# A change to a kernel

A Trainium2 kernel in raw Bass. Each change is traced through the code before it is run; then its result is given, and at the end why.

## The inputs

From the reference program:

~~~python
kernel_name = 'mk_xattn_ffn_d1_seqx_r4_7d5f06'
~~~

The reference program's inputs, by name, type and shape:

~~~text
x: float32 [32, 256, 256]
ctx_1024: float32 [32, 256, 256]
mask_BxS2_bf0: bool [32, 256]
L0_xattn_Wq: float32 [256, 1024]
L0_xattn_Wk: float32 [256, 1024]
L0_xattn_Wv: float32 [256, 1024]
L0_xattn_Wo: float32 [1024, 256]
L0_xattn_bo: float32 [256]
L0_ffn_router_w: float32 [32, 256]
L0_ffn_router_b: float32 [32]
L0_ffn_weights1: float32 [32, 256, 64]
L0_ffn_bias1: float32 [32, 64]
L0_ffn_weights2: float32 [32, 64, 256]
L0_ffn_bias2: float32 [32, 256]
~~~

## The kernel

This version passes the check below. Parts that the changes do not touch are left out, as marked.

~~~python
import numpy as np
import concourse.bass as bass
import concourse.mybir as mybir
F32 = mybir.dt.float32
F32R = mybir.dt.float32r
BF16 = mybir.dt.bfloat16
I32 = mybir.dt.int32
U32 = mybir.dt.uint32
U8 = mybir.dt.uint8
ALU = mybir.AluOpType
ACT = mybir.ActivationFunctionType
AX = mybir.AxisListType
B, N, D, H, DH = 32, 256, 256, 16, 64
INNER = H * DH
E, FH_ = 32, 64
PAIRS = H // 2
STEPS = B * PAIRS
TOK = B * N
PAGE = 128
PAGES = (TOK - (E - 1) + PAGE - 1) // PAGE + (E - 1)
ROW = 260
C_MEAN, C_RSTD, C_ID, C_EXP = 256, 257, 258, 259
GRP = 5
NRT, NFW, NFX, NFO = 24, 3, 4, 8
NFH = 3
NGRP = PAGES // GRP
ROUND = 1.5 * 2.0 ** 23 * PAGE
WARM = 15
PG = 15
FLT_MAX = float(np.finfo(np.float32).max)
EPS = 1e-5
ITEMS = [("v", 1, 0), ("xT", 0, 1), ("v", 2, 0), ("v", 3, 0), None, ("v", 0, 1), ("x2T", 0, -1), None]
AHEAD = 3
SPLIT_ROWS = B - 2
K_LG = 15
SLOTS = 4
NXR = 3
FIRST, LAST = -13, STEPS + 20
def later(b):
    return 5 if b < SPLIT_ROWS - 1 else 2 if b < SPLIT_ROWS else 0
def items_of(i):
    row, k = i // PAIRS, i % PAIRS
    out = []
    if 0 <= i + AHEAD < STEPS:
        out.append(("qk", (i + AHEAD) // PAIRS, (i + AHEAD) % PAIRS))
    if i == -1:
        out.append(("v", 0, 0))
    elif ITEMS[k] and i != -3:
        kind, idx, ahead = ITEMS[k]
        out.append((kind, row + ahead, idx))
    out += [("lg", b, 0) for b in range(B) if i == PAIRS * b + K_LG + later(b)]
    return [it for it in out if 0 <= it[1] < B]
def attention_ffn_kernel(nc, x, ctx, mask, wq, wk, wv, wo, bo, rwt, rb, w1, w2, b1, out):
    from contextlib import ExitStack
# ... lines 55 to 57 left out
    order = [it for i in range(FIRST, LAST) for it in items_of(i)]
    seq = {it: n for n, it in enumerate(order)}
    with ExitStack() as c:
        def sb(name, shape, dt=F32):
            return c.enter_context(nc.sbuf_tensor(name, shape, dt))
        def sem(name):
            return c.enter_context(nc.semaphore(name))
        pages = nc.dram_tensor("pages", [PAGES * PAGE, ROW], F32, kind="Internal").ap()
        pages_g = pages.rearrange("(g p) c -> p g c", p=128)
        with nc.sbuf_tensor("wqkv", [128, 6, 2, INNER], F32R) as WW:
            W = {n: [WW[:, 2 * k + part, :, :] for part in range(2)] for k, n in enumerate("qkv")}
        EW = sb("ew", [128, E, 2 * FH_ + D])
        WO = (sb("woh", [128, PAIRS, D], F32R), sb("wol", [128, PAIRS, D], F32R))
        RWT = sb("rwt", [128, 2, E])
        RB = sb("rb", [128, 2, E])
        BO = sb("bo", [128, 2, D])
# ... lines 74 to 81 left out
        X = sb("x", [128, 2, 2, D])
        CT = sb("ct", [128, 2, 2, N])
        XBO = sb("xbo", [128, 2, 2, D])
        XH = sb("xh", [128, 2, D])
        XT = (sb("xth", [128, 2, 2, N], F32R), sb("xtl", [128, 2, 2, N], F32R))
        CTT = (sb("ctth", [128, 2, 2, N], F32R), sb("cttl", [128, 2, 2, N], F32R))
        QK = sb("qk", [128, SLOTS, 4, N], F32R)
        QK2 = sb("qk2", [128, SLOTS, 2, 2, N], F32R)
        KD = sb("kd", [128, SLOTS, 2, N], F32R)
        V = sb("v", [128, 2, 2, INNER])
        PBT = sb("pbt", [128, 2, 2, 2, 386])
        PB, PT = PBT[:, 0, :, :, :], PBT[:, 1, :, :, :]
        OT = (sb("oth", [128, 2, N], F32R), sb("otl", [128, 2, N], F32R))
        MK = sb("mk", [128, 2, N], U8)
        MF = sb("mf", [128, N])
        MN = sb("mn", [128, N])
        M = sb("m", [128, 2, 384])
        DG = sb("dg", [128, 2, 128])
# ... lines 100 to 102 left out
        st2, ve2 = sb("st2", [128, 2, 6]), sb("ve2", [128, 2])
        nm, sm, rc = (sb(n, [128, 2, 4]) for n in ("nm", "sm", "rc"))
        sd = sb("sd", [128, 2, 2])
        XR = sb("xr", [128, NXR, 2, ROW])
        XX = sb("xx", [128, 2, 2, D])
        XH2, X2T = XX[:, 0, :, :], XX[:, 1, :, :]
        LG = sb("lg", [128, 2, E])
        LS = sb("ls", [128, 2, E])
        X2P = sb("x2p", [128, 3, 2, N], BF16)
        RWP = sb("rwp", [128, 2, 3, E], BF16)
        rw_rest = sb("rwrest", [128, 2, E])
        mx8 = sb("mx8", [128, 2, 8])
        ix8 = sb("ix8", [128, 2, 8], U32)
        ixf = sb("ixf", [128, 2])
        OH = sb("oh", [128, 2, E], BF16)
        RK = sb("rk", [128, 2, E])
        cnt = sb("cnt", [128, 2, E])
        lim, off = sb("lim", [128, E]), sb("off", [128, E])
        incl = sb("incl", [128, 2, E])
        pg_d, need_t, lo, pg_nl, pg_D, pg_nD = (sb(n, [128, E]) for n in ("pgd", "need", "lo", "pgnl", "pgD", "pgnD"))
        pg_g, pg_gd, pg_a0, pg_a, pg_s = (sb(n, [128, 2, E]) for n in ("pgg", "pggd", "pga0", "pga", "pgs"))
        adr = sb("adr", [128, 2])
        adri = sb("adri", [128, 2, 2], I32)
        v_flat = V[:, :, :, :].rearrange("p a t n -> p (a t n)")
        pbt_flat = PBT[:, :, :, :, :].rearrange("p k a h n -> p (k a h n)")
        ct_flat = CT[:, :, :, :].rearrange("p a c n -> p (a c n)")
        x_flat = X[:, :, :, :].rearrange("p a t d -> p (a t d)")
        xbo_flat = XBO[:, :, :, :].rearrange("p a t d -> p (a t d)")
        xr_flat = XR[:, :, :, :].rearrange("p a t c -> p (a t c)")
        xx_flat = XX[:, :, :, :].rearrange("p a t d -> p (a t d)")
        def parts(a, n, count, at=0):
            return [a[:, at + j * n:at + (j + 1) * n] for j in range(count)]
        RT = parts(v_flat, ROW, 15) + parts(pbt_flat, ROW, NRT - 15)
        FX = parts(xx_flat, D, 4)
        FXT, FHT = parts(x_flat, D, 2), parts(x_flat, 128, NFH, 2 * D)
        FW = parts(xr_flat, 2 * FH_, NFW)
        B1 = xbo_flat[:, 0:E]
        FO = [MF[:, :], MN[:, :], DG[:, :, :].rearrange("p j n -> p (j n)")] + parts(M[:, :, :].rearrange("p j n -> p (j n)"), D, 3) + parts(XH[:, :, :].rearrange("p t d -> p (t d)"), D, 2)
        PIECES = [("q", 0, 128), ("k", 0, 128), ("q", 128, 512), ("k", 128, 512), ("v", 0, 512), ("q", 512, 1024), ("k", 512, 1024),
                  ("v", 512, 1024), ("o", 0, 4), ("o", 4, 8)]
        STG = [v_flat[:, 0:256], v_flat[:, 256:512], v_flat[:, 512:1280], v_flat[:, 1280:2048], pbt_flat[:, 0:1024], xr_flat[:, 0:1024],
               xx_flat[:, :], pbt_flat[:, 1544:2568], v_flat[:, 2048:3072], v_flat[:, 3072:4096]]
        def piece(k, part):
            n, c0, c1 = PIECES[k]
            if n == "o":
                return STG[k].rearrange("p (c n) -> p c n", n=D), WO[part][:, c0:c1, :]
            return STG[k].rearrange("p (c n) -> p c n", c=2), W[n][part][:, :, c0:c1]
        PS = c.enter_context(nc.psum_tensor("ps", [128, 8, 512], F32))
        B_S, B_PT, B_O, B_WO, B_IT = 0, 2, 4, 5, 6
        B_H, B_Y = 2, 4
        SCORES = ((B_S + 1, 0, 1, 1), (B_S, 0, 0, 0), (B_S, 128, 1, 0), (B_S, N, 0, 1))
        RKP = PS[:, B_O, 320:320 + 3 * E]
        l_w = [sem(f"l_w{k}") for k in range(len(PIECES))]
        l_qk = [sem(f"l_qk{j}") for j in range(SLOTS)]
        l_c = [sem(f"l_c{j}") for j in range(5)]
        l_x, l_ct, l_mk = ([sem(f"{n}{j}") for j in range(2)] for n in ("l_x", "l_ct", "l_mk"))
        l_pre = sem("l_pre")
        w_lo = [sem(f"w_lo{k}") for k in range(len(PIECES))]
        p_s, p_it, p_pt, p_pv, p_wo, p_rk = (sem(n) for n in ("p_s", "p_it", "p_pt", "p_pv", "p_wo", "p_rk"))
        a_w, a_ex, a_pt, a_oh, a_xt, a_ct, a_qk, a_v, a_x2t = (
            sem(n) for n in ("a_w", "a_ex", "a_pt", "a_oh", "a_xt", "a_ct", "a_qk", "a_v", "a_x2t"))
        (v_c, v_mx, v_rc, v_pn, v_ol, v_xt, v_st, v_xh, v_dg, v_x2, v_s2, v_xh2, v_lg, v_oh, v_cn, v_pg, v_ad, v_t, v_ql, v_fx, v_m8, v_mi, v_ex, v_ls) = (
            sem(n) for n in ("v_c", "v_mx", "v_rc", "v_pn", "v_ol", "v_xt", "v_st", "v_xh", "v_dg", "v_x2", "v_s2", "v_xh2",
                             "v_lg", "v_oh", "v_cn", "v_pg", "v_ad", "v_t", "v_ql", "v_fx", "v_m8", "v_mi", "v_ex", "v_ls"))
        g_c, g_rs, g_xb, g_m, g_r2, g_id, g_t, g_kd, g_ct, g_rw, g_p = (
            sem(n) for n in ("g_c", "g_rs", "g_xb", "g_m", "g_r2", "g_id", "g_t", "g_kd", "g_ct", "g_rw", "g_p"))
        g_sc = [[sem(f"g_sc{j}{t}") for t in range(2)] for j in range(NXR)]
        f_rt = [sem(f"f_rt{j}") for j in range(NRT)]
        f_w = [sem(f"f_w{j}") for j in range(3)]
        f_o = [sem(f"f_o{j}") for j in range(NFO)]
        fv_x, fp_t, fa_t, fa_w, fp_h, fa_h, fp_y, fv_o, fv_1 = (
            sem(n) for n in ("fv_x", "fp_t", "fa_t", "fa_w", "fp_h", "fa_h", "fp_y", "fv_o", "fv_1"))
        def waiter(eng):
            seen = {}
            def need(s, n):
                if n > seen.get(s.name, 0):
                    seen[s.name] = n
                    eng.wait_ge(s, n)
            return need
        def evacuated(n):
            if n < 0:
                return []
            kind, b, idx = order[n]
            return {"xT": [(a_xt, b + 1), (v_xt, b + 1)], "qk": [(a_qk, PAIRS * b + idx + 1), (v_ql, PAIRS * b + idx + 1)], "v": [(a_v, 4 * b + idx + 1)],
                    "x2T": [(a_x2t, b + 1)], "lg": [(v_lg, b + 1)]}[kind]
        def flat(a):
            return a.rearrange("p c n -> p (c n)")
        def bank_of(it):
            return B_IT + seq[it] % 2
        def step_of(b, k):
            return PAIRS * b + k + (later(b) if k >= K_LG else 0)
        def jobs(i, k):
            for b in range(B):
                if step_of(b, k) == i:
                    return b
        SPLITS = {-8: (0, 1), -7: (2,), -6: (3,), -2: (4,), -1: (5, 6), 0: (7,), 2: (8,), 4: (9,)}
        DVE_SPLITS = 5
        K_ST1, K_RS1, K_XH = -11, -9, -8
        K_LOAD, K_CT, K_M, K_DG, K_XB = -16, -8, -6, -1, -3
        K_X2, K_RS2, K_XH2, K_RK, K_PG, K_ADDR = 11, 11, 13, 18, 19, 22
        K_SPLIT = 16
        def split_low(eng, need, k):
            need(a_w, k + 1)
            src, hi = piece(k, 0)
            eng.tensor_tensor(piece(k, 1)[1], src, hi.bitcast(F32), ALU.subtract).then_inc(w_lo[k], 1)
        def expert_of(eng, need, j):
            need(f_rt[j % NRT], 16 * (j // NRT + 1))
            return eng.value_load(RT[j % NRT][0:1, C_EXP:C_EXP + 1].bitcast(I32), min_val=0, max_val=E - 1)
        block = c.enter_context(nc.Block())
        @block.sync
        def _(sp):
            need = waiter(sp)
            def load_x(b):
                if b >= 2:
                    need(v_xh, 2 * (b - 1))
                    need(g_xb, b - 1)
                sp.dma_start(X[:, b % 2, :, :], x_v[b]).then_inc(l_x[b % 2], 16)
            def load_context(b):
                if b >= 2:
                    need(g_ct, b - 1)
                sp.dma_start(CT[:, b % 2, :, :], c_v[b]).then_inc(l_ct[b % 2], 16)
            def load_mask(b):
                if b >= 2:
                    need(g_m, 4 * (b - 1))
                sp.dma_start(MK[:, b % 2, :], mask[b].partition_broadcast(128)).then_inc(l_mk[b % 2], 16)
            def load(b):
                load_x(b)
                load_context(b)
                if b >= 2:
                    load_mask(b)
            def spread(i):
                j = i % SLOTS
                need(g_kd, 1)
                need(v_ql, i + 1)
                need(p_s, 2 * (i - SLOTS + 1))
                for h in range(2):
                    own, other = slice(64 * h, 64 * h + 64), slice(64 - 64 * h, 128 - 64 * h)
                    sp.dma_start(QK2[own, j, h, :, :].bitcast(F32), QK[own, j, 0:2, :].bitcast(F32)).then_inc(l_qk[j], 16)
                    sp.dma_start(QK2[other, j, h, :, :].bitcast(F32), QK[own, j, 0:4:3, :].bitcast(F32)).then_inc(l_qk[j], 16)
                    sp.dma_start(KD[own, j, :, 128 * h:128 * h + 128].bitcast(F32), QK[own, j, 1:4:2, 0:128].bitcast(F32)).then_inc(l_qk[j], 16)
            def weights(k):
                n, c0, c1 = PIECES[k]
                src = {"q": wq, "k": wk, "v": wv, "o": wo}[n].rearrange("(c p) n -> p c n", p=128)
                sp.dma_start(piece(k, 0)[0], src[:, c0:c1, :] if n == "o" else src[:, :, c0:c1]).then_inc(l_w[k], 16)
            def constants():
                sp.dma_start(RWT[:, :, :], rwt.rearrange("(c p) e -> p c e", p=128)).then_inc(l_c[2], 16)
                sp.dma_start(RB[:, 0, :], rb.partition_broadcast(128)).then_inc(l_c[3], 16)
                sp.dma_start(RB[:, 1, :], rb.partition_broadcast(128)).then_inc(l_c[4], 16)
            load(0)
            for k in range(2):
                weights(k)
            load_mask(0)
            for k in range(2, 5):
                weights(k)
            load_x(1)
            sp.dma_start(BO[:, 0, :], bo.partition_broadcast(128)).then_inc(l_c[0], 16)
            sp.dma_start(BO[:, 1, :], bo.partition_broadcast(128)).then_inc(l_c[1], 16)
            weights(5)
            weights(6)
            load_context(1)
            weights(7)
            between = {0: (lambda: load_mask(1),), 1: (lambda: weights(8),), 2: (constants,), 3: (lambda: weights(9),)}
            need(g_c, 2)
            for i in range(FIRST, LAST):
                if 0 <= i + AHEAD < STEPS:
                    spread(i + AHEAD)
                    for load_next in between.get(i + AHEAD, ()):
                        load_next()
                b = jobs(i, K_LOAD)
                if b is not None and b >= 2:
                    load(b)
                g = i - 2
                if 0 <= g < NGRP:
                    sp.dma_start(pages_g[:, GRP * g:GRP * g + GRP, :],
                                 pre[:, :].unsqueeze(1).to_broadcast([128, GRP, ROW])).then_inc(l_pre, 16)
            need(p_it, max(seq[("qk", B - 1, PAIRS - 1)], seq[("v", B - 1, 3)]) + 1)
            sp.dma_start(EW[:, :, 0:2 * FH_], w1).then_inc(f_w[0], 16)
            sp.dma_start(EW[0:FH_ + 1, :, 2 * FH_:], w2).then_inc(f_w[1], 16)
            need(v_x2, B)
            sp.dma_start(B1[0:FH_, :], b1).then_inc(f_w[2], 16)
            for j in range(NXR):
                for t in range(2):
                    need(g_sc[j][t], 16 * len(range(j, B, NXR)))
            need(p_pv, STEPS)
            for j in range(PAGES):
                if j >= NRT:
                    need(fv_o, j - NRT + 1)
                    need(f_o[(j - NRT) % NFO], 16 * ((j - NRT) // NFO + 1))
                sp.dma_start(RT[j % NRT], pages[j * PAGE:j * PAGE + PAGE, :]).then_inc(f_rt[j % NRT], 16)
            for j in range(NFO):
                need(f_o[j], 16 * len(range(j, PAGES, NFO)))
        @block.tensor
        def _(pe):
            need = waiter(pe)
            need(v_c, 1)
            for _ in range(WARM):
                pe.matmul(PS[:, B_S, :], ones[:, :], ones[:, :].unsqueeze(1).to_broadcast([128, 4, 128]), start=True, stop=True)
            need(g_c, 13)
            def product(dst, stat, mov, first, last):
                (sh, sl), (mh, ml) = stat, mov
                pe.matmul(dst, sh, mh, start=first, stop=False)
                pe.matmul(dst, sh, ml, start=False, stop=False)
                return pe.matmul(dst, sl, mh, start=False, stop=last)
            def item(it):
                kind, b, idx = it
                n = seq[it]
                j = b % 2
                bank = PS[:, bank_of(it), :]
# ... lines 311 to 318 left out
                elif kind == "qk":
                    for k in (0, 1) if idx == 0 else (2, 3) if idx < 4 else (5, 6):
                        need(w_lo[k], 1)
                    need(g_ct, b + 1)
                    cols = slice(idx * 128, idx * 128 + 128)
                    for half, w, a in ((1, "k", CTT), (0, "q", XT)):
                        if w == "q":
                            need(a_xt, b + 1)
                        for n, (part, lo) in enumerate(((0, 0), (1, 0), (0, 1))):
                            if w == "q" and lo:
                                need(v_xt, b + 1)
                            for ch in range(2):
                                ins = pe.matmul(bank[:, half * N:half * N + N], W[w][part][:, ch, cols], a[lo][:, j, ch, :],
                                                start=n == 0 and ch == 0, stop=n == 2 and ch == 1)
                elif kind == "v":
                    t, half = idx % 2, idx // 2
                    need(w_lo[4 if half == 0 else 7], 1)
                    need(g_ct, b + 1)
                    for ch in range(2):
                        ins = product(bank, [a[:, j, ch, t * 128:t * 128 + 128] for a in CTT],
                                      [w[:, ch, half * 512:half * 512 + 512] for w in W["v"]], ch == 0, ch == 1)
                elif kind == "x2T":
                    need(v_xh2, 2 * (b + 1))
                    for ch in range(2):
                        for t in range(2):
                            ins = pe.transpose(bank[:, ch * 256 + t * 128:ch * 256 + t * 128 + 128],
                                               XH2[:, t, ch * 128:ch * 128 + 128], ident[:, :])
                elif kind == "lg" and b < SPLIT_ROWS:
                    need(g_rw, 5)
                    need(g_p, 5 * (b + 1))
                    for t in range(2):
                        for ch in range(2):
                            for part in range(3):
                                n = E * (3 - part)
                                ins = pe.matmul(bank[:, t * 3 * E:t * 3 * E + n], X2P[:, part, ch, t * 128:t * 128 + 128],
                                                RWP[:, ch, 0:3 - part, :].rearrange("p c e -> p (c e)"),
                                                start=ch == 0 and part == 0, stop=ch == 1 and part == 2, skip_group_check=True)
                elif kind == "lg":
                    need(l_c[2], 16)
                    need(a_x2t, b + 1)
                    for t in range(2):
                        for ch in range(2):
                            ins = pe.matmul(bank[:, t * E:t * E + E], X2T[:, ch, t * 128:t * 128 + 128], RWT[:, ch, :],
                                            start=ch == 0, stop=ch == 1)
                ins.then_inc(p_it, 1)
            def scores(i):
                j = i % SLOTS
                need(l_qk[j], 96 * (i // SLOTS + 1))
                need(v_mx, 4 * i)
                def second(h, dst):
                    r = slice(64 * h, 64 * h + 64)
                    pe.matmul(dst, QK2[:, j, h, 0, 128:N], QK2[:, j, h, 1, :], start=True, stop=False)
                    return pe.matmul(dst, QK[r, j, 2, 128:N], QK[r, j, 1, :], start=False, stop=True)
                second(1, PS[:, B_S + 1, 0:N]).then_inc(p_s, 1)
                for n, (q, k) in enumerate(((0, 0), (0, 1), (2, 0))):
                    pe.matmul(PS[:, B_S, 0:N], QK[:, j, q, 0:128], KD[:, j, k, :], start=n == 0, stop=n == 2)
                second(0, PS[:, B_S, N:2 * N]).then_inc(p_s, 1)
            def transposes(i):
                for h in range(2):
                    need(v_pn, 4 * i + 3 + h)
                    need(a_pt, 2 * (i - 1) + h + 1)
                    for k in range(3):
                        ins = pe.transpose(PS[:, B_PT + h, k * 128 + k // 2:k * 128 + k // 2 + 128],
                                           PB[:, i % 2, h, k * 128:k * 128 + 128], ident[:, :])
                    ins.then_inc(p_pt, 1)
            def ranks_of(b):
                i = min(step_of(b, K_RK) - 2, STEPS)
                need(v_oh, 2 * (b + 1))
                need(a_oh, i)
                need(v_ol, i)
                pe.matmul(RKP[:, 0:E], tri[:, :], OH[:, 0, :], start=True, stop=True)
                pe.matmul(RKP[:, E:2 * E], tri[:, :], OH[:, 1, :], start=True, stop=False)
                pe.matmul(RKP[:, E:2 * E], ones[:, :], OH[:, 0, :], start=False, stop=True)
                pe.matmul(RKP[:, 2 * E:3 * E], ones[:, :], OH[:, 0, :], start=True, stop=False)
                pe.matmul(RKP[:, 2 * E:3 * E], ones[:, :], OH[:, 1, :], start=False, stop=True).then_inc(p_rk, 1)
            def values(i):
                b, p = divmod(i, PAIRS)
                j = b % 2
                need(a_oh, i)
# ... lines 398 to 400 left out
                need(v_c, 5)
                need(a_v, 4 * b + (2 if p < 4 else 4))
                for k in range(2):
                    for h in range(2):
# ... lines 405 to 408 left out
            def project(i):
                b, p = divmod(i, PAIRS)
                need(w_lo[8 + p // 4], 1)
                need(a_oh, i + 1)
# ... lines 413 to 415 left out
                for t in range(2):
                    (oh, ol), (wh, wl) = [a[:, i % 2, t * 128:t * 128 + 128] for a in OT], [w[:, p, :] for w in WO]
                    dst = PS[:, B_WO, t * D:t * D + D]
                    pe.matmul(dst, oh, wh, start=p == 0 and t == 0, stop=False, skip_group_check=True)
                    pe.matmul(dst, oh, wl, start=False, stop=False, skip_group_check=True)
                    ins = pe.matmul(dst, ol, wh, start=False, stop=p == PAIRS - 1, skip_group_check=True)
                ins.then_inc(p_wo, 1)
            def keep_warm(n):
                need(v_mx, 4 * STEPS)
                for _ in range(n):
                    pe.matmul(PS[:, B_S, :], XT[0][:, 0, 0, 0:128], XT[0][:, 0, :, :], start=True, stop=True)
# ... lines 427 to 449 left out
            def f_transposes(j):
                need(fv_x, j + 1)
                if j < 2:
                    need(v_mx, 4 * STEPS)
                need(fa_t, j - 1)
                for ch in range(2):
                    ins = pe.transpose(PS[:, j % 2, ch * 128:ch * 128 + 128], FX[j % NFX][:, ch * 128:ch * 128 + 128], ident[:, :])
                ins.then_inc(fp_t, 1)
            experts = {}
            def f_hidden(j):
                need(fa_t, j + 1)
                need(fa_w, j + 1)
                need(fa_h, j - 1)
                for ch in range(2):
                    ins = pe.matmul(PS[0:FH_, B_H + j % 2, 0:128], FW[j % NFW][:, ch * FH_:ch * FH_ + FH_],
                                    FXT[j % 2][:, ch * 128:ch * 128 + 128], start=ch == 0, stop=ch == 1)
                ins.then_inc(fp_h, 1)
            def f_out(j):
                need(f_w[1], 16)
                need(fa_h, j + 1)
                need(fv_o, j - 1)
                pe.matmul(PS[:, B_Y + j % 2, 0:D], FHT[j % NFH][0:FH_ + 1, :],
                          EW[0:FH_ + 1, bass.ds(experts[j], 1), 2 * FH_:].rearrange("p e n -> p (e n)"), start=True, stop=True).then_inc(fp_y, 1)
# ... lines 473 to 478 left out
            for j in range(PAGES + 2):
                if j < PAGES:
                    experts[j] = expert_of(pe, need, j)
                for k, job in enumerate((f_transposes, f_hidden, f_out)):
                    if 0 <= j - k < PAGES:
                        job(j - k)
        @block.scalar
        def _(act):
            need = waiter(act)
            def split(k):
                need(l_w[k], 16)
                src, hi = piece(k, 0)
                act.copy(hi, src).then_inc(a_w, 1)
            def evacuate(it):
                kind, b, idx = it
                if kind == "lg":
                    return
                j = b % 2
                bank = PS[:, bank_of(it), :]
                need(p_it, seq[it] + 1)
                if kind == "xT":
                    act.copy(XT[0][:, j, :, :].rearrange("p c n -> p (c n)"), bank).then_inc(a_xt, 1)
                elif kind == "qk":
                    i = PAIRS * b + idx
                    need(p_s, 2 * (i - SLOTS + 1))
                    act.copy(QK[:, i % SLOTS, 0:2, :].rearrange("p s n -> p (s n)"), bank).then_inc(a_qk, 1)
                elif kind == "v":
                    for k in range(4) if b == 0 else (8, 9):
                        need(w_lo[k], 1)
                    t, half = idx % 2, idx // 2
                    act.copy(V[:, j, t, half * 512:half * 512 + 512], bank).then_inc(a_v, 1)
                else:
                    need(g_p, 5 * min(b, SPLIT_ROWS))
                    act.copy(X2T[:, :, :].rearrange("p c n -> p (c n)"), bank).then_inc(a_x2t, 1)
            def context_high(b):
                need(l_ct[b % 2], 16 * (b // 2 + 1))
                if b >= 2:
                    need(p_it, max(seq[("qk", b - 2, PAIRS - 1)], seq[("v", b - 2, 3)]) + 1)
                act.copy(flat(CTT[0][:, b % 2, :, :]), flat(CT[:, b % 2, :, :])).then_inc(a_ct, 1)
            for i in range(FIRST, LAST):
                its = items_of(i)
                for k in SPLITS.get(i, ()):
                    split(k)
                if i == 0:
                    for it in its:
                        evacuate(it)
                    its = []
                b = jobs(i, K_CT)
                if b is not None:
                    context_high(b)
# ... lines 529 to 533 left out
                if 0 <= i < STEPS:
                    for n, (_bank, _at, h, qb) in enumerate(SCORES):
                        q = 2 * h + qb
                        need(v_mx, 4 * i + n + 1)
# ... lines 538 to 550 left out
            def f_w1(j):
                need(f_w[0], 16)
                need(fp_h, j - NFW + 1)
                act.copy(FW[j % NFW], EW[:, bass.ds(experts[j], 1), 0:2 * FH_].rearrange("p e n -> p (e n)")).then_inc(fa_w, 1)
            def f_relu(j):
                need(f_w[2], 16)
                need(fp_h, j + 1)
                need(fp_y, j - NFH + 1)
                act.activation(FHT[j % NFH][0:FH_, :], PS[0:FH_, B_H + j % 2, 0:128], ACT.Relu, scale=1.0,
                               bias=B1[0:FH_, bass.ds(experts[j], 1)]).then_inc(fa_h, 1)
            def f_xt(j):
                need(fp_t, j + 1)
                need(fp_h, j - 1)
                act.copy(FXT[j % 2], PS[:, j % 2, 0:D]).then_inc(fa_t, 1)
            need(p_it, len(order))
            need(fv_1, NFH)
            for j in range(NXR):
# ... lines 568 to 578 left out
        def _(dve):
            need = waiter(dve)
            at = [0]
            def chain(ins):
                at[0] += 1
                ins.then_inc(v_t, 1)
                need(v_t, at[0])
# ... lines 586 to 589 left out
            def qk_low(it):
                i = PAIRS * it[1] + it[2]
                need(a_qk, i + 1)
                dve.tensor_tensor(QK[:, i % SLOTS, 2:4, :].rearrange("p s n -> p (s n)"), PS[:, bank_of(it), :],
                                  QK[:, i % SLOTS, 0:2, :].rearrange("p s n -> p (s n)").bitcast(F32), ALU.subtract).then_inc(v_ql, 1)
            def x_low(it):
                b = it[1]
                hi, lo = [flat(t[:, b % 2, :, :]) for t in XT]
                need(a_xt, b + 1)
                dve.tensor_tensor(lo, PS[:, bank_of(it), :], hi.bitcast(F32), ALU.subtract).then_inc(v_xt, 1)
            def stats1(b, t):
                need(l_x[b % 2], 16 * (b // 2 + 1))
                need(g_rs, 2 * b)
                need(v_st, 4 * b)
                need(v_xh, 2 * b)
                dve.bn_stats(st1[:, t, :], X[:, b % 2, t, :]).then_inc(v_st, 1)
            def moments1(b):
                for t in range(2):
                    need(v_st, 4 * b + t + 1)
                    dve.bn_aggr(mv1[:, t, :], st1[:, t, :]).then_inc(v_st, 1)
            def norm1(b):
                need(g_rs, 2 * (b + 1))
                need(v_st, 4 * (b + 1))
                if b >= 1:
                    need(p_it, seq[("xT", b - 1, 0)] + 1)
                for t in range(2):
                    dve.tensor_scalar(XH[:, t, :], X[:, b % 2, t, :], mv1[:, t, 0:1], rs1[:, t:t + 1],
                                      ALU.subtract, ALU.mult).then_inc(v_xh, 1)
            def degenerate(b):
                j = b % 2
                need(g_m, 4 * (b + 1))
                need(v_dg, 3 * b)
                need(v_fx, PAIRS * (b - 1))
                need(v_rc, 3 * PAIRS * (b - 1))
                dve.tensor_tensor_scan(DG[:, j, :], MF[:, 0:128], MF[:, 0:128], 1.0, ALU.mult, ALU.min).then_inc(v_dg, 1)
                dve.tensor_reduce(dgr[:, :], M[:, j, 0:128], AX.X, ALU.max).then_inc(v_dg, 1)
                need(v_dg, 3 * b + 2)
                dve.tensor_scalar(dg4[:, j, :], dgr[:, 0:1].to_broadcast([128, 2]),
                                  -FLT_MAX, float(N - 128), ALU.is_equal, ALU.mult).then_inc(v_dg, 1)
            def masked(i):
                b = i // PAIRS
                need(g_m, 4 * (b + 1))
                need(w_lo[4], 1)
                need(p_pt, 2 * (i - 1))
                need(a_ex, 4 * (i - 1))
                for n, (bank, at, h, qb) in enumerate(SCORES):
                    need(p_s, 2 * i + (n > 0) + 1)
                    q, s, width = 2 * h + qb, slice(qb * 128, 128 + 256 * qb), 128 + 128 * qb
                    dve.tensor_tensor_reduce(out=PB[:, i % 2, h, s], in0=PS[:, bank, at:at + width], in1=M[:, b % 2, s], scale=-0.125,
                                             scalar=FLT_MAX, op0=ALU.add, op1=ALU.min, accum_out=nm[:, i % 2, q:q + 1]).then_inc(v_mx, 1)
            def normalise(i):
                b, j = i // PAIRS, i % 2
                need(a_ex, 4 * i + 4)
                need(v_dg, 3 * (b + 1))
# ... lines 644 to 648 left out
                dve.reciprocal(recs[:, :, 0], sd[:, j, :]).then_inc(v_rc, 1)
                for n, q in enumerate((1, 3, 0, 2)):
                    need(v_rc, 3 * i + (2 if n < 2 else 3))
                    h, qb = q // 2, q % 2
                    buf = PB[:, j, h, qb * 128:128 + 256 * qb]
                    dve.tensor_scalar(buf, buf, rc[:, j, q:q + 1], None, ALU.mult).then_inc(v_pn, 1)
            def mean_rows(k):
                need(p_pv, k + 1)
                need(v_dg, 3 * (k // PAIRS + 1))
                dve.scalar_tensor_tensor(PS[:, B_O, 0:128], DG[:, k // PAIRS % 2, :], PS[:, B_O, N:N + 1], PS[:, B_O, 0:128],
                                         ALU.mult, ALU.add).then_inc(v_fx, 1)
            def o_low(k):
                need(a_oh, k + 1)
                dve.tensor_tensor(OT[1][:, k % 2, :], PS[:, B_O, 0:N], OT[0][:, k % 2, :].bitcast(F32), ALU.subtract).then_inc(v_ol, 1)
            def residual(b):
                j = b % NXR
                need(p_wo, PAIRS * (b + 1))
                need(g_xb, b + 1)
                for t in range(2):
                    need(g_sc[j][t], 16 * (b // NXR))
                need(w_lo[5], 1)
                dve.tensor_tensor(XR[:, j, :, 0:D], PS[:, B_WO, :].rearrange("p (t d) -> p t d", t=2), XBO[:, b % 2, :, :],
                                  ALU.add).then_inc(v_x2, 1)
            def stats2(b):
                need(v_x2, b + 1)
                need(v_s2, 4 * b)
                for t in range(2):
                    dve.bn_stats(st2[:, t, :], XR[:, b % NXR, t, 0:D]).then_inc(v_s2, 1)
            def moments2(b):
                for t in range(2):
                    need(v_s2, 4 * b + t + 1)
                    dve.bn_aggr(XR[:, b % NXR, t, C_MEAN:C_RSTD + 1], st2[:, t, :]).then_inc(v_s2, 1)
            def norm2(b):
                j = b % NXR
                need(g_r2, 2 * (b + 1))
                need(v_s2, 4 * (b + 1))
                if b >= 1:
                    need(p_it, seq[("x2T", b - 1, 0)] + 1)
                need(w_lo[6], 1)
                for t in range(2):
                    dve.tensor_scalar(XH2[:, t, :], XR[:, j, t, 0:D], XR[:, j, t, C_MEAN:C_MEAN + 1], XR[:, j, t, C_RSTD:C_RSTD + 1],
                                      ALU.subtract, ALU.mult).then_inc(v_xh2, 1)
            def logits(b):
                it = ("lg", b, 0)
                need(p_it, seq[it] + 1)
                need(l_c[3], 16)
                need(l_c[4], 16)
                need(v_mi, 2 * b)
                if b < SPLIT_ROWS:
                    need(v_lg, b)
                    dve.tensor_reduce(LS[:, :, :], PS[:, bank_of(it), 0:6 * E].rearrange("p (t c e) -> p t e c", t=2, c=3), AX.X,
                                      ALU.add).then_inc(v_ls, 1)
                    need(v_ls, b + 1)
                    sums = LS[:, :, :]
                else:
                    sums = PS[:, bank_of(it), 0:2 * E].rearrange("p (t e) -> p t e", t=2)
                dve.tensor_tensor(LG[:, :, :], sums, RB[:, :, :], ALU.add).then_inc(v_lg, 1)
            def greatest(b):
                need(v_lg, b + 1)
                for t in range(2):
                    dve.max(mx8[:, t, :], LG[:, t, :]).then_inc(v_m8, 1)
            def expert(b):
                need(v_m8, 2 * (b + 1))
                need(v_ex, 2 * b)
                for t in range(2):
                    dve.max_index(ix8[:, t, :], mx8[:, t, :], LG[:, t, :]).then_inc(v_mi, 1)
            def expert_out(b):
                need(v_mi, 2 * (b + 1))
                need(v_oh, 2 * b)
                dve.tensor_copy(ixf[:, :], ix8[:, :, 0]).then_inc(v_ex, 1)
                dve.tensor_copy(XR[:, b % NXR, :, C_EXP].bitcast(I32), ix8[:, :, 0]).then_inc(v_ex, 1)
            def one_hot(b):
                need(v_ex, 2 * (b + 1))
                need(v_ad, b)
                need(p_rk, b)
                for t in range(2):
                    dve.tensor_scalar(OH[:, t, :], iota[:, :], ixf[:, t:t + 1], None, ALU.is_equal).then_inc(v_oh, 1)
            def ranks(b):
                need(p_rk, b + 1)
                need(p_pv, min(step_of(b, K_RK) - 1, STEPS))
                need(v_cn, 2 * b)
                need(v_pg, PG * b)
                old, new = cnt[:, b % 2, :], cnt[:, (b + 1) % 2, :]
                dve.tensor_tensor(RK[:, :, :], RKP[:, 0:2 * E].rearrange("p (t e) -> p t e", t=2),
                                  old.unsqueeze(1).to_broadcast([128, 2, E]), ALU.add).then_inc(v_cn, 1)
                dve.tensor_tensor(new, RKP[:, 2 * E:3 * E], old, ALU.add).then_inc(v_cn, 1)
            def paged(b, k):
                need(v_pg, PG * b + k)
            def two(a):
                return a[:, :].unsqueeze(1).to_broadcast([128, 2, E])
            def new_rows(b):
                need(v_cn, 2 * b + 2)
                paged(b, 0)
                dve.scalar_tensor_tensor(pg_d[:, :], cnt[:, (b + 1) % 2, :], (PAGE - 1) / 2, lim[:, :], ALU.add, ALU.subtract).then_inc(v_pg, 1)
                dve.tensor_tensor(pg_g[:, :, :], RK[:, :, :], two(lim), ALU.is_ge).then_inc(v_pg, 1)
                dve.tensor_tensor(pg_a0[:, :, :], RK[:, :, :], two(off), ALU.add).then_inc(v_pg, 1)
            def new_pages(b):
                paged(b, 1)
                dve.tensor_scalar(need_t[:, :], pg_d[:, :], ROUND, ROUND, ALU.add, ALU.subtract).then_inc(v_pg, 1)
            def hand_out(b):
                paged(b, 4)
                dve.tensor_tensor_scan(incl[:, b % 2, :], onesf[:, :], need_t[:, :], incl[:, (b + 1) % 2, E - 1:E], ALU.mult, ALU.add).then_inc(v_pg, 1)
                dve.tensor_tensor(pg_nl[:, :], need_t[:, :], lo[:, :], ALU.add).then_inc(v_pg, 1)
            def shift(b):
                paged(b, 6)
                dve.tensor_tensor(pg_D[:, :], incl[:, b % 2, :], pg_nl[:, :], ALU.subtract).then_inc(v_pg, 1)
            def moved(b):
                paged(b, 7)
                dve.tensor_tensor(pg_gd[:, :, :], pg_g[:, :, :], two(pg_D), ALU.mult).then_inc(v_pg, 1)
            def place(b):
                paged(b, 8)
                dve.tensor_tensor(pg_a[:, :, :], pg_a0[:, :, :], pg_gd[:, :, :], ALU.add).then_inc(v_pg, 1)
            def select(b):
                paged(b, 9)
                for t in range(2):
                    dve.tensor_tensor_reduce(out=pg_s[:, t, :], in0=OH[:, t, :], in1=pg_a[:, t, :], scale=1.0, scalar=0.0,
                                             op0=ALU.mult, op1=ALU.add, accum_out=adr[:, t:t + 1]).then_inc(v_pg, 1)
            def addresses(b):
                paged(b, 11)
                if b >= 2:
                    for t in range(2):
                        need(g_sc[(b - 2) % NXR][t], 16 * ((b - 2) // NXR + 1))
                dve.tensor_copy(adri[:, b % 2, :], adr[:, :]).then_inc(v_ad, 1)
                dve.scalar_tensor_tensor(pg_nD[:, :], need_t[:, :], 0.0, pg_D[:, :], ALU.is_gt, ALU.mult).then_inc(v_pg, 1)
                dve.tensor_tensor(lim[:, :], lim[:, :], need_t[:, :], ALU.add).then_inc(v_pg, 1)
            def update(b):
                paged(b, 12)
                dve.tensor_tensor(off[:, :], off[:, :], pg_nD[:, :], ALU.add).then_inc(v_pg, 1)
                dve.tensor_tensor(lo[:, :], pg_nl[:, :], pg_nD[:, :], ALU.add).then_inc(v_pg, 1)
            need(g_c, 13)
            need(v_c, 4)
            FIRSTLY = ((K_PG, ranks),)
            EARLY = ((K_ST1 + 2, moments1), (K_XH, norm1), (K_DG, degenerate),
                     (K_X2, residual), (K_X2, stats2), (K_X2, moments2), (K_XH2, norm2), (K_LG + 1, greatest), (K_LG + 2, expert_out),
                     (K_PG, new_rows), (K_PG + 1, hand_out), (K_PG + 2, moved), (K_PG + 3, select), (K_PG + 4, update))
            LATE = ((K_ST1, lambda b: stats1(b, 0)), (K_ST1 + 1, lambda b: stats1(b, 1)),
                    (K_PG, new_pages), (K_PG + 1, shift), (K_PG + 2, place), (K_PG + 3, addresses),
                    (K_LG, logits), (K_LG + 1, expert), (K_LG + 2, one_hot))
            def run_jobs(i, todo):
                for k, job in todo:
                    b = jobs(i, k)
                    if b is not None:
                        job(b)
            for i in range(FIRST, LAST):
                its = items_of(i)
                for k in SPLITS.get(i, ()):
                    if k < DVE_SPLITS:
                        split_low(dve, need, k)
                if i == 0:
                    qk_low(its[0])
                    its = []
                if i == 1:
                    need(w_lo[7], 1)
                    dve.memset(PT[:, :, :, 385:386], 1.0 / N).then_inc(v_c, 1)
                run_jobs(i, FIRSTLY)
                if 0 <= i - 3 < STEPS:
                    mean_rows(i - 3)
                if 0 <= i < STEPS:
                    masked(i)
                if 0 <= i - 3 < STEPS:
                    o_low(i - 3)
                run_jobs(i, EARLY)
                if 0 <= i < STEPS:
                    normalise(i)
                for it in its:
                    if it[0] == "qk":
                        qk_low(it)
                    elif it[0] == "xT":
                        x_low(it)
                run_jobs(i, LATE)
            def f_norm(j):
                need(f_rt[j % NRT], 16 * (j // NRT + 1))
                need(fp_t, j - NFX + 1)
                r = RT[j % NRT]
                dve.tensor_scalar(FX[j % NFX], r[:, 0:D], r[:, C_MEAN:C_MEAN + 1], r[:, C_RSTD:C_RSTD + 1],
                                  ALU.subtract, ALU.mult).then_inc(fv_x, 1)
            def f_final(j):
                need(fp_y, j + 1)
                need(f_o[j % NFO], 16 * (j // NFO))
                dve.scalar_tensor_tensor(FO[j % NFO], PS[:, B_Y + j % 2, 0:D], 0.0, RT[j % NRT][:, 0:D],
                                         ALU.max, ALU.add).then_inc(fv_o, 1)
            need(p_pv, STEPS)
            for k in range(NFH):
                dve.memset(FHT[k][FH_:FH_ + 1, :], 1.0).then_inc(fv_1, 1)
            for j in range(-NFX + 1, PAGES + 2):
                if 0 <= j + NFX - 1 < PAGES:
                    f_norm(j + NFX - 1)
                if 0 <= j - 2 < PAGES:
                    f_final(j - 2)
        @block.gpsimd
        def _(gp):
            need = waiter(gp)
            at = [0]
            def chain(ins):
                at[0] += 1
                ins.then_inc(g_t, 1)
                need(g_t, at[0])
            done = [0]
            def const(ins):
                done[0] += 1
                ins.then_inc(g_c, 1)
                need(g_c, done[0])
            const(gp.memset(pre[:, :], 0.0))
            const(gp.memset(pre[:, C_ID:C_ID + 1].bitcast(I32), TOK))
            const(gp.memset(ident[:, :], 1.0))
            const(gp.affine_select(ident[:, :], ident[:, :], [[-1, 128]], ALU.is_equal, 0.0, base=0, channel_multiplier=1))
            const(gp.memset(tri[:, :], 1.0))
            const(gp.affine_select(tri[:, :], tri[:, :], [[1, 128]], ALU.is_gt, 0.0, base=0, channel_multiplier=-1))
            const(gp.iota(iota_i[:, :], [[1, E]], base=0, channel_multiplier=0))
            const(gp.tensor_copy(iota[:, :], iota_i[:, :]))
            const(gp.memset(mhalf[:, :], -0.5))
            const(gp.memset(lim[:, :], 0.0))
            const(gp.memset(off[:, :], 0.0))
            const(gp.memset(lo[:, :], 0.0))
            const(gp.memset(onesf[:, :], 1.0))
            def rstd1(b):
                need(v_st, 4 * (b + 1))
                need(v_xh, 2 * b)
                chain(gp.tensor_scalar(ve1[:, :], mv1[:, :, 1], EPS, None, ALU.add))
                gp.tensor_tensor(rs1[:, :], ve1[:, :], mhalf[:, :], ALU.pow).then_inc(g_rs, 2)
                need(g_rs, 2 * (b + 1))
            def context_low(b):
                hi, lo = [flat(t[:, b % 2, :, :]) for t in CTT]
                need(a_ct, b + 1)
                gp.tensor_tensor(lo, flat(CT[:, b % 2, :, :]), hi.bitcast(F32), ALU.subtract).then_inc(g_ct, 1)
            def bf16_parts(sem, done, rest, values, parts):
                for n, part in enumerate(parts):
                    left = rest if n else values
                    gp.tensor_copy(part, left).then_inc(sem, 1)
                    need(sem, done + 2 * n + 1)
                    if n < 2:
                        gp.tensor_tensor(rest, left, part, ALU.subtract).then_inc(sem, 1)
                        need(sem, done + 2 * n + 2)
            def split_router():
                need(l_c[2], 16)
                bf16_parts(g_rw, 0, rw_rest[:, :, :], RWT[:, :, :], [RWP[:, :, n, :] for n in range(3)])
            def split_x2(b):
                if b >= SPLIT_ROWS:
                    return
                need(a_x2t, b + 1)
                if b >= 1:
                    need(p_it, seq[("lg", b - 1, 0)] + 1)
                x2 = flat(X2T[:, :, :])
                bf16_parts(g_p, 5 * b, x2, x2, [flat(X2P[:, n, :, :]) for n in range(3)])
            def x_bias(b):
                need(l_c[0], 16)
                need(l_c[1], 16)
                need(l_x[b % 2], 16 * (b // 2 + 1))
                need(v_x2, b - 1)
                gp.tensor_tensor(XBO[:, b % 2, :, :], X[:, b % 2, :, :], BO[:, :, :], ALU.add).then_inc(g_xb, 1)
            def mask_tile(b):
                j = b % 2
                need(l_mk[j], 16 * (b // 2 + 1))
                need(v_dg, 3 * b)
                need(v_mx, 4 * PAIRS * (b - 1))
                gp.tensor_copy(MF[:, :], MK[:, j, :]).then_inc(g_m, 1)
                need(g_m, 4 * b + 1)
                gp.tensor_scalar(MN[:, :], MF[:, :], -FLT_MAX, None, ALU.mult).then_inc(g_m, 1)
                need(g_m, 4 * b + 2)
                gp.affine_select(M[:, j, 0:128], MN[:, 0:128], [[-1, 128]], ALU.is_ge, -FLT_MAX, base=0,
                                 channel_multiplier=1).then_inc(g_m, 1)
                gp.affine_select(M[:, j, 128:384], MN[:, :], [[-1, 256]], ALU.is_ge, -FLT_MAX, base=128,
                                 channel_multiplier=1).then_inc(g_m, 1)
                need(g_m, 4 * b + 4)
            def rstd2(b):
                j = b % NXR
                need(v_s2, 4 * (b + 1))
                gp.tensor_scalar(ve2[:, :], XR[:, j, :, C_RSTD], EPS, None, ALU.add).then_inc(g_r2, 1)
                need(g_r2, 2 * b + 1)
                gp.tensor_tensor(XR[:, j, :, C_RSTD], ve2[:, :], mhalf[:, :], ALU.pow).then_inc(g_r2, 1)
                gp.iota(XR[:, j, :, C_ID].bitcast(I32), [[128, 2]], base=N * b, channel_multiplier=1).then_inc(g_id, 1)
            def dispatch(b):
                need(v_ad, b + 1)
                need(g_id, b + 1)
                need(l_pre, 16 * NGRP)
                for t in range(2):
                    gp.indirect_dma_start(pages[:, :], bass.IndirectOffsetOnAxis(adri[:, b % 2, t:t + 1], 0), XR[:, b % NXR, t, :], None,
                                          bounds_check=PAGES * PAGE - 1, oob_is_err=False).then_inc(g_sc[b % NXR][t], 16)
            for i in range(FIRST, LAST):
                if i == PAIRS:
                    split_router()
                if i == K_M:
                    gp.memset(KD[:, :, :, :].bitcast(F32), 0.0).then_inc(g_kd, 1)
                for k in SPLITS.get(i, ()):
                    if k >= DVE_SPLITS:
                        split_low(gp, need, k)
                for k, job in ((K_RS1, rstd1), (K_CT, context_low), (K_M, mask_tile), (K_XB, x_bias), (K_RS2, rstd2), (K_SPLIT, split_x2), (K_ADDR, dispatch)):
                    b = jobs(i, k)
                    if b is not None:
                        job(b)
            for j in range(PAGES):
                need(fv_o, j + 1)
                gp.indirect_dma_start(out_v, bass.IndirectOffsetOnAxis(RT[j % NRT][:, C_ID:C_ID + 1].bitcast(I32), 0), FO[j % NFO], None,
                                      bounds_check=TOK - 1, oob_is_err=False).then_inc(f_o[j % NFO], 16)
_OUTS = [((B, N, D), "float32")]
def kernel(x, ctx_1024, mask_BxS2_bf0, L0_xattn_Wq, L0_xattn_Wk, L0_xattn_Wv, L0_xattn_Wo, L0_xattn_bo, L0_ffn_router_w,
           L0_ffn_router_b, L0_ffn_weights1, L0_ffn_bias1, L0_ffn_weights2, L0_ffn_bias2):
    import numpy as _np
    import concourse.bacc as _bacc
    from concourse import mybir as _mybir
    from concourse.bass_utils import run_bass_kernel_spmd as _run
    w1 = _np.asarray(L0_ffn_weights1).reshape(E, 2, 128, FH_).transpose(2, 0, 1, 3).reshape(128, E, 2 * FH_)
    w2 = _np.concatenate([_np.asarray(L0_ffn_weights2), _np.asarray(L0_ffn_bias2)[:, None, :]], 1).transpose(1, 0, 2)
    given = {"x": x, "ctx": _np.asarray(ctx_1024).transpose(0, 2, 1), "mask": mask_BxS2_bf0, "wq": L0_xattn_Wq, "wk": L0_xattn_Wk,
             "wv": L0_xattn_Wv, "wo": L0_xattn_Wo, "bo": L0_xattn_bo, "rwt": _np.asarray(L0_ffn_router_w).T,
             "rb": L0_ffn_router_b, "w1": w1, "w2": w2, "b1": _np.asarray(L0_ffn_bias1).T}
    nc = _bacc.Bacc("TRN2", target_bir_lowering=False, num_devices=1)
    arrays, args = {}, []
    for name, a in given.items():
        a = _np.ascontiguousarray(a)
        arrays[f"in_{name}_dram"] = a
        args.append(nc.dram_tensor(f"in_{name}_dram", a.shape, _mybir.dt.from_np(a.dtype), kind="ExternalInput").ap())
    for i, (shape, dtype) in enumerate(_OUTS):
        args.append(nc.dram_tensor(f"out_{i}_dram", shape, _mybir.dt.from_np(_np.dtype(dtype)), kind="ExternalOutput").ap())
    attention_ffn_kernel(nc, *args)
    r = _run(nc, [arrays], core_ids=[0])
    return r.results[0]["out_0_dram"]
~~~

## The check

Each version is built for the chip and then run in the instruction-level simulator with its race detector on. The run must end, and the outputs must be finite and agree with the reference within bounds. A version can fail by a data race, a semaphore race, a deadlock, NaN or inf, wrong values, a read of memory that it has not written, or a refusal by the build. The simulator fills memory that was never written with NaN and refuses most reads of bytes that still belong to an earlier tile.

## Change 1, to the kernel above

~~~diff
--- before.py
+++ after.py
@@ -200,7 +200,7 @@
         K_ST1, K_RS1, K_XH = -11, -9, -8
         K_LOAD, K_CT, K_M, K_DG, K_XB = -16, -8, -6, -1, -3
         K_X2, K_RS2, K_XH2, K_RK, K_PG, K_ADDR = 11, 11, 13, 18, 19, 22
-        K_SPLIT = 16
+        K_SPLIT = (14, 14, 16, 17, 19)
         def split_low(eng, need, k):
             need(a_w, k + 1)
             src, hi = piece(k, 0)
@@ -882,14 +882,18 @@
             def split_router():
                 need(l_c[2], 16)
                 bf16_parts(g_rw, 0, rw_rest[:, :, :], RWT[:, :, :], [RWP[:, :, n, :] for n in range(3)])
-            def split_x2(b):
-                if b >= SPLIT_ROWS:
-                    return
-                need(a_x2t, b + 1)
-                if b >= 1:
-                    need(p_it, seq[("lg", b - 1, 0)] + 1)
-                x2 = flat(X2T[:, :, :])
-                bf16_parts(g_p, 5 * b, x2, x2, [flat(X2P[:, n, :, :]) for n in range(3)])
+            def split_x2(b, n):
+                if n == 0:
+                    need(a_x2t, b + 1)
+                    if b >= 1:
+                        need(p_it, seq[("lg", b - 1, 0)] + 1)
+                else:
+                    need(g_p, 5 * b + n)
+                x2, part = flat(X2T[:, :, :]), flat(X2P[:, n // 2, :, :])
+                if n % 2:
+                    gp.tensor_tensor(x2, x2, part, ALU.subtract).then_inc(g_p, 1)
+                else:
+                    gp.tensor_copy(part, x2).then_inc(g_p, 1)
             def x_bias(b):
                 need(l_c[0], 16)
                 need(l_c[1], 16)
@@ -932,10 +936,14 @@
                 for k in SPLITS.get(i, ()):
                     if k >= DVE_SPLITS:
                         split_low(gp, need, k)
-                for k, job in ((K_RS1, rstd1), (K_CT, context_low), (K_M, mask_tile), (K_XB, x_bias), (K_RS2, rstd2), (K_SPLIT, split_x2), (K_ADDR, dispatch)):
+                for k, job in ((K_RS1, rstd1), (K_CT, context_low), (K_M, mask_tile), (K_XB, x_bias), (K_RS2, rstd2), (K_ADDR, dispatch)):
                     b = jobs(i, k)
                     if b is not None:
                         job(b)
+                for n, k in enumerate(K_SPLIT):
+                    b, r = divmod(i - k, PAIRS)
+                    if r == 0 and 0 <= b < SPLIT_ROWS:
+                        split_x2(b, n)
             for j in range(PAGES):
                 need(fv_o, j + 1)
                 gp.indirect_dma_start(out_v, bass.IndirectOffsetOnAxis(RT[j % NRT][:, C_ID:C_ID + 1].bitcast(I32), 0), FO[j % NFO], None,
~~~

### Trace

1. The diff, hunk by hunk.
 - Hunk 1: `K_SPLIT` changes from 16 to the tuple `(14, 14, 16, 17, 19)`.
 - Hunk 2: `split_x2(b)`, which issued five GpSimd instructions in a run, becomes `split_x2(b, n)`, which issues one. Buffers are X2T and X2P. Semaphores are `g_p`, `a_x2t` and `p_it`.
 - Hunk 3: `(K_SPLIT, split_x2)` leaves the job tuple. A new loop after the jobs issues part n at `i = 8*b + k`, for `0 <= b < SPLIT_ROWS` (30). It does not go through `jobs` or `step_of`, so `later(b)` is not added.

2. Data content of the five parts. Old: copy X2P[0], subtract, copy X2P[1], subtract, copy X2P[2]. New: n=0 gives `gp.tensor_copy(part, x2)` with `n // 2` = 0. n=1 subtracts X2P[0] from x2 in place. n=2 copies to X2P[1]. n=3 subtracts X2P[1]. n=4 copies to X2P[2]. In the old call `rest` and `values` were both x2, so the operands agree one for one. X2T is fp32 and X2P bf16, both in SBUF, so GpSimd touches no PSUM. Values close.

3. Are the five parts ordered against each other? The Trainium skill's GPSIMD page says consecutive Pool instructions are no barrier between cores. Each part with n > 0 issues `need(g_p, 5 * b + n)`. For row 0 the waits are 1, 2, 3, 4. For row 14 they are 71 to 74, and for row 29 they are 146 to 149. Each is the count after exactly all earlier increments. n=0 has no `g_p` wait, but for b >= 1 it waits for `lg` of row b-1 in `p_it`, and PE issued that after `need(g_p, 5 * (b + 1))` for that row, which is 5b. The increments are therefore ordered.

4. Can X2P or X2T be overwritten while in use? n=0 overwrites X2P[0] after the `p_it` wait, which covers the PE reads of all three parts of row b-1. n=2 and n=4 follow n=0. X2T for row b is written by ACT after `need(g_p, 5 * min(b, SPLIT_ROWS))`, so after part 4 of row b-1. Part 0 waits on `a_x2t`, and the in-place subtracts precede the next evacuation through that same `g_p` wait. Closed for races.

5. GpSimd program positions for early rows. Row 0: parts at i = 14, 14, 16, 17, 19. The x2T item of row b comes where `ITEMS[6]` with ahead -1 applies, at i = 8(b+1)+6 = 8b+14, so at 14. The `lg` item of row 0 is at 0+15+5 = 20. Part 4 at 19 comes before 20. Old position: 0+16+5 = 21. Part 0 of row 1 is at 22 and waits on `lg` of row 0 from position 20. That position is earlier, so nothing circular appears.

6. Middle row, b=14: parts at 126, 126, 128, 129, 131, with `lg` at 112+20 = 132. GpSimd jobs at 131: `rstd2` of row 15, since 120+11 = 131, and `dispatch` of row 13, since 104+22+5 = 131. Both stand before part 4 in the loop body. They wait for DVE work of iteration 131. `logits(14)` sits at DVE iteration 132, so DVE reaches the end of 131 without it. Closed.

7. Row 28: `later(28)` is 5 because 28 < 29. `lg` and `logits` at 224+20 = 244, part 4 at 243. GpSimd jobs at 243 are `rstd2(29)` (232+11) and `dispatch(27)` (216+27), again needing DVE only up to 243. Closed.

8. Row 29: `later(29)` is 2, because 29 < 29 is false and 29 < 30 is true. `lg` is placed at 232+15+2 = 249, and DVE runs `logits(29)` at step_of(29, 15) = 249 in `LATE`. The new parts are at 246, 246, 248, 249 and 251. Part 4 is two positions after the `lg` position. Is anything ahead of it on GpSimd that needs DVE or PE past 249?

9. GpSimd at i = 251: the job loop comes first. `jobs(251, K_RS2)` finds b=30, since 240+11 = 251 and 11 < `K_LG` adds no delay. `rstd2(30)` starts with `need(v_s2, 4 * (b + 1))`, which is 124. `v_s2` is raised only in `stats2` and `moments2`, four per row. Rows 0 to 29 give 120. Row 30's four come from DVE jobs `(K_X2, stats2)` and `(K_X2, moments2)` in `EARLY` at iteration 251. Also `jobs(251, K_ADDR)` gives b=28 (224+22+5 = 251), and `dispatch(28)` needs `v_ad` 29 from `addresses(28)`, at DVE iteration 251 too. Only after both does `split_x2(29, 4)` come.

10. DVE at iteration 249: `logits(29)` issues `need(p_it, seq[it] + 1)` for `("lg", 29, 0)`. The DVE program cannot reach 251 before that wait is met. `p_it` gets one increment per item, from PE in `order`.

11. PE for that item, branch `b < SPLIT_ROWS`: `need(g_p, 5 * (b + 1))` = 150. The total increments on `g_p` are 30 * 5 = 150, the last being part 4 of row 29. At that time `g_p` can reach 149 at most, from part 3 at GpSimd iteration 249.

12. The cycle: GpSimd waits in `rstd2(30)` for `v_s2` >= 124. DVE waits in `logits(29)` for the `lg` item. PE waits for `g_p` >= 150. The increment to 150 stands behind `rstd2(30)` on GpSimd. The hidden order of the PE loop does not matter, because DVE's wait names the `lg` item itself and the item's own wait is printed.

13. Did the old position avoid it? Old split of row 29: step_of(29, 16) = 232+16+2 = 250, all five instructions there, ahead of `rstd2(30)` and `dispatch(28)` at 251. GpSimd jobs before 250 reach at most x_bias(31) at 248-3 = 245, `rstd2(29)` and `dispatch(27)` at 243. So the old code closed, and the missing `later` term with offset 19 is what crosses 251.

14. Remaining places. Part 0 of row 29 at 246 waits on `lg` of row 28 at 244, which closes. No space is added and no name lacks a writer: X2P parts are all written before `g_p` 5(b+1). Rows 30 and 31 use the fp32 path and issue no split.

15. Weighing: no race, no unwritten read and no wrong value was found in the five parts. The cycle at row 29 is certain on every schedule, since it rests only on program order and exact counts. The forecast is a hang near step 249, with PE, DVE and GpSimd waiting on each other.

Verdict before the run: it deadlocks (chance of passing: 3 in 100).

### Result

The version deadlocked.

~~~text
DeadlockException: Deadlock detected!
simulate(): machine quiescent with 35 timeline(s) still parked — deadlock:
  core 0 I-15827: parked on SemWait { wait: SyncWait { sync_type: semaphore, id: 185, ant_name: Some("g_p"), wait_mode: sem_ge_imm, wait_value: Some(150), wait_reg: None }, receive_overhead_ns: 29 }
  core 0 I-2325: parked on SemWait { wait: SyncWait { sync_type: semaphore, id: 169, ant_name: Some("v_ql"), wait_mode: sem_ge_imm, wait_value: Some(254), wait_reg: None }, receive_overhead_ns: 0 }
  core 0 I-24377: parked on SemWait { wait: SyncWait { sync_type: semaphore, id: 170, ant_name: Some("v_fx"), wait_mode: sem_ge_imm, wait_value: Some(248), wait_reg: None }, receive_overhead_ns: 4 }
  core 0 I-35745: parked on SemWait { wait: SyncWait { sync_type: semaphore, id: 137, ant_name: Some("p_it"), wait_mode: sem_ge_imm, wait_value: Some(471), wait_reg: None }, receive_overhead_ns: 7 }
~~~

## Trying a fix

Steps 8 to 12 found this fault: `g_p` 150 is PE's wait for `lg` of row 29, whose fifth part stands behind `rstd2(30)` at 251. Only four of 35 parked timelines are printed. The repair must issue row 29's parts before its earlier `lg` position, 249.

~~~diff
--- before.py
+++ after.py
@@ -942,7 +942,7 @@
                         job(b)
                 for n, k in enumerate(K_SPLIT):
-                    b, r = divmod(i - k, PAIRS)
-                    if r == 0 and 0 <= b < SPLIT_ROWS:
-                        split_x2(b, n)
+                    for b in range(SPLIT_ROWS):
+                        if i == PAIRS * b + min(k, K_LG + later(b) - 1):
+                            split_x2(b, n)
             for j in range(PAGES):
                 need(fv_o, j + 1)
~~~

For rows 0 to 28 the bound is 19, so nothing moves. For row 29 it is 16: the parts fall at 246, 246, 248, 248 and 248, in order, ahead of `rstd2(30)` and `dispatch(28)` at 251. Counts still end at 150, and each part keeps its wait. The remaining risk is a fault in the tail that the hang hid; the unchanged later code makes that small. Chance of passing: 94 in 100.

The patched version passed the check.

The run confirms that row 29's parts, issued ahead of `rstd2(30)`, end the hang (the patched version was not run on a chip). The patch cures the fault and gives up part of row 29's spread: its last three parts share 248. "must issue row 29's parts before its earlier `lg` position, 249" is too strict: the kernel before the change issued them at 250 and passed. No other row moves.

## Why change 1 failed

The rule comes from the code: an increment that another engine waits for may not stand, on its in-order queue, behind a wait that can be met, directly or through further engines, only after that increment. Before the change, `jobs` with offset 16 put all five parts of row 29 at 250, one iteration ahead of `rstd2(30)`. A chip would hang too, because the waits are unsatisfiable by program order; the Trainium skill's page on debugging hangs lists such waits as a cause.

The trace in hindsight. The verdict was right: steps 9 to 12 decided it. The message bears out DVE's stop as well: `order` holds 480 items, nine follow the `lg` item of row 29, and so `logits(29)` waits for `p_it` at 471. The last clause of step 13 blames the missing `later` term loosely: adding `later(29)` = 2 to 19 would give 253, later still. The fault is the fixed 19, which suits rows whose `lg` is at offset 20, but not row 29, whose `lg` is at offset 17. The patched version takes one less than the row's `lg` offset as its bound. PE's parking on `g_p` agrees with step 12, which set the hidden PE loop order aside. The `v_s2` wait of step 9 is not among the printed lines and rests on the code. No second fault showed.

To carry over. When instructions on an in-order queue are re-placed by a fixed offset that drops a row-dependent delay, recompute the positions of the last rows, where the delay shrinks. For each moved increment, check whether a wait now ahead of it on its engine needs an engine that is itself held until that increment.
